# A change to a kernel

A Trainium2 kernel in Tile. Each change is traced through the code before it is run; then its result is given, and at the end why.

## The inputs

From the reference program:

~~~python
kernel_name = 'mk_conv_preact_d2_conv_nchw256_27b024'
~~~

The reference program's inputs, by name, type and shape:

~~~text
x: float32 [8, 256, 64, 64]
L0_conv_w1: float32 [32, 256]
L0_conv_b1: float32 [32]
L0_conv_w2: float32 [32, 256]
L0_conv_b2: float32 [32]
L0_conv_w3: float32 [256, 256]
L0_conv_b3: float32 [256]
L0_conv_bn1_g: float32 [320]
L0_conv_bn1_b: float32 [320]
L0_conv_bn1_m: float32 [320]
L0_conv_bn1_v: float32 [320]
L0_conv_cw1: float32 [32, 320]
L0_conv_bn2_g: float32 [32]
L0_conv_bn2_b: float32 [32]
L0_conv_bn2_m: float32 [32]
L0_conv_bn2_v: float32 [32]
L0_conv_cw2: float32 [288, 32]
L0_conv_cb2: float32 [288]
L1_conv_Wq: float32 [256, 256]
L1_conv_bq: float32 [256]
L1_conv_Wk: float32 [256, 256]
L1_conv_bk: float32 [256]
L1_conv_Wv: float32 [256, 256]
L1_conv_bv: float32 [256]
L1_conv_Wp: float32 [64, 2]
L1_conv_bp: float32 [64]
L1_conv_Wfc: float32 [2304, 256]
L1_conv_w1: float32 [256, 1, 3, 3]
L1_conv_w2: float32 [256, 1, 3, 3]
L1_conv_rate1: float32 []
L1_conv_rate2: float32 []
~~~

## The kernel

This version passes the check below.

~~~python
from contextlib import ExitStack
import numpy as np
import concourse.bass as bass
import concourse.tile as tile
from concourse import mybir
from concourse.masks import make_identity
from concourse._compat import with_exitstack
F32 = mybir.dt.float32
BF16 = mybir.dt.bfloat16
AF = mybir.ActivationFunctionType
ALU = mybir.AluOpType
AX = mybir.AxisListType
PSUM = bass.MemoryType.PSUM
DRAM = bass.MemoryType.DRAM
P = 128
C = 256
NCT = C // P
H = W = 64
HW = H * W
R = 8
BAND = R * W
NB = H // R
GN_EPS = 1e-5
BN_EPS = 1e-5
REL = 32
KK = 9
NG = P // REL
NTAP = KK * NCT
KT = (NTAP + NG - 1) // NG
HP = W + 2
HR = R + 2
HEADS = 4
HD = C // HEADS
KA = 7
PAD = KA // 2
WP = W + 2 * PAD
TQ = 8
NT = W // TQ
NQ = TQ * TQ
RP = R + 2 * PAD
KW = TQ + 2 * PAD
NKEY = KW * KW
CHUNK = R * KW
NPROB = 2 * CHUNK
KPIECE = R // 2
NEG = -1.0e30
AHEAD = NB + 3
AHEAD0 = 2 * NB + 4
STEPS = NCT * NT // 2
CB3, CBQ, CBK, CBP, CWP0, CWP1, CW1, CW2, CBV, CB2 = 0, 1, 2, 3, 4, 5, 6, 15, 24, 25
NCHAN = 34
PG, PB, PM, PV, PB21, PG2, PB2, PM2, PV2 = 0, 3, 6, 9, 12, 13, 14, 15, 16
NPAR = 17
RLOC, RR1, RR2 = 0, WP, WP + 1
NROW = WP + 2
def taps(first, last, i, j):
    r0, r1 = max(first, 1 - i), min(last, H + 1 - i)
    return r0, r1, max(0, 1 - j), min(W, W + 1 - j)
@with_exitstack
def conv_layers_kernel(ctx: ExitStack, tc: tile.TileContext, ins: dict, out: bass.AP):
    nc = tc.nc
    x_in = ins["x"]
    B = x_in.shape[0]
    const = ctx.enter_context(tc.tile_pool(name="const", bufs=1))
    def x_tile(name):
        return w0.tile([P, NCT, BAND], F32, tag="x", name=name, bufs=6)
    def load_x(b, i, use):
        t = x_tile(f"x_{use}_{b}_{i}")
        nc.sync.dma_start(
            out=t, in_=x_in[b].rearrange("(t p) n -> p t n", p=P)[:, :, i * BAND : (i + 1) * BAND]
        )
        return t
    def load(name, shape, src=None):
        t = const.tile(shape, F32, name=f"c_{name}")
        nc.scalar.dma_start(out=t, in_=ins[name] if src is None else src)
        return t
    gmat = load("gmat", [P, P])
    par = load("par", [P, NPAR])
    chan = load("chan", [P, NCT, NCHAN], ins["chan"].rearrange("(t p) n -> p t n", p=P))
    rowp = load("rowp", [P, NROW], ins["rowp"].partition_broadcast(P))
    w12 = load("w12", [P, NCT, P], ins["w12"].rearrange("(t p) n -> p t n", p=P))
    w3 = load("w3", [P, NCT, C], ins["w3"].rearrange("(t p) n -> p t n", p=P))
    c1 = load("c1", [P, 3, P])
    c2 = load("c2", [P, KT, P])
    wq = load("wq", [P, NCT, C], ins["wq"].rearrange("(t p) n -> p t n", p=P))
    wk = load("wk", [P, NCT, C], ins["wk"].rearrange("(t p) n -> p t n", p=P))
    wv = load("wv", [P, NCT, C], ins["wv"].rearrange("(t p) n -> p t n", p=P))
    wfc = const.tile([P, NCT, KK - 1, C], F32, name="c_wfc")
    wfc_in = ins["wfc"].rearrange("(t p) k n -> p t k n", p=P)
    nc.scalar.dma_start(out=wfc, in_=wfc_in[:, :, : KK - 1])
    ident = const.tile([P, P], F32, name="ident")
    make_identity(nc, ident)
    identb = const.tile([P, NQ], BF16, name="identb")
    maskb = const.tile([P, NKEY], BF16, name="maskb")
    with tc.tile_pool(name="setup", bufs=1) as setup:
        mask32 = setup.tile([P, NQ + NKEY], F32, name="mask32")
        nc.scalar.dma_start(out=mask32, in_=ins["mask"])
        nc.vector.tensor_copy(identb, mask32[:, :NQ])
        nc.vector.tensor_copy(maskb, mask32[:, NQ:])
    probs = [const.tile([P, 2, NPROB], F32, name=f"prob_{i}") for i in range(3)]
    for t in probs:
        nc.gpsimd.memset(t, 0.0)
    def rstd_(out_, var, eps):
        nc.vector.tensor_scalar(out_, var, eps, None, ALU.add)
        nc.scalar.activation(out_, out_, AF.Sqrt)
        nc.vector.reciprocal(out_, out_)
    bn1s = const.tile([P, 3], F32, name="bn1s")
    bn1b = const.tile([P, 3], F32, name="bn1b")
    bn2s = const.tile([P, 1], F32, name="bn2s")
    bn2b = const.tile([P, 1], F32, name="bn2b")
    for s, t, g, b_, m, v, n, p in (
        (bn1s, bn1b, PG, PB, PM, PV, 3, P),
        (bn2s, bn2b, PG2, PB2, PM2, PV2, 1, P),
    ):
        rstd_(s, par[:p, v : v + n], BN_EPS)
        nc.vector.tensor_mul(s, s, par[:p, g : g + n])
        nc.vector.tensor_mul(t, s, par[:p, m : m + n])
        nc.vector.tensor_sub(t, par[:p, b_ : b_ + n], t)
    with tc.tile_pool(name="last", bufs=1) as setup:
        last = setup.tile([P, NCT, 1, C], F32, name="last")
        nc.scalar.dma_start(out=last, in_=wfc_in[:, :, KK - 1 :])
        for kt in range(NCT):
            nc.vector.tensor_sub(wfc[:, kt], wfc[:, kt], last[:, kt].to_broadcast([P, KK - 1, C]))
    bq = const.tile([P, NCT], F32, name="bq")
    for ct in range(NCT):
        nc.vector.tensor_scalar(bq[:, ct : ct + 1], chan[:, ct, CBQ : CBQ + 1], HD**-0.5, None, ALU.mult)
    rate1, rate2 = rowp[:, RR1 : RR1 + 1], rowp[:, RR2 : RR2 + 1]
    nc.vector.tensor_scalar(wv, wv, rate1, None, ALU.mult)
    bv = const.tile([P, NCT], F32, name="bv")
    for ct in range(NCT):
        nc.vector.tensor_mul(bv[:, ct : ct + 1], chan[:, ct, CBV : CBV + 1], rate1)
    loc = rowp[:, RLOC : RLOC + WP]
    pecol = const.tile([P, WP], F32, name="pecol")
    perow = const.tile([P, WP], F32, name="perow")
    nc.vector.tensor_scalar(
        pecol, loc, chan[:, 0, CWP0 : CWP0 + 1], chan[:, 0, CBP : CBP + 1], ALU.mult, ALU.add
    )
    nc.vector.tensor_scalar(perow, loc, chan[:, 0, CWP1 : CWP1 + 1], None, ALU.mult)
    stat = ctx.enter_context(tc.tile_pool(name="stat", bufs=2))
    w0 = ctx.enter_context(tc.tile_pool(name="l0", bufs=2))
    w1 = ctx.enter_context(tc.tile_pool(name="l1", bufs=2))
    ps = ctx.enter_context(tc.tile_pool(name="ps", bufs=1, space=PSUM))
    dram = ctx.enter_context(tc.tile_pool(name="dram", bufs=3 * NB, space=DRAM))
    def bn_stats(st, xt, ct, i):
        nc.vector.bn_stats(st[:, ct, i, :], xt[:, ct, :])
    class Image:
        def __init__(self):
            self.x2, self.x3, self.h2, self.xc, self.x1 = {}, {}, {}, {}, {}
            self.yp, self.vc, self.vt, self.xr, self.pe = {}, {}, {}, {}, {}
            self.qb, self.kb, self.hid, self.sums = {}, {}, {}, {}
    images = [Image() for b in range(B)]
    place, later = [0], []
    def after(n, f):
        later.append((place[0] + n, f))
    def advance():
        place[0] += 1
        ready = [f for p, f in later if p <= place[0]]
        later[:] = [d for d in later if d[0] > place[0]]
        for f in ready:
            f()
    def gn_affine(st, name, done):
        mv = stat.tile([P, NCT, 2], F32, name=f"mv_{name}", tag="mv")
        for ct in range(NCT):
            nc.vector.bn_aggr(mv[:, ct, :], st[:, ct, :, :])
        mean, var = mv[:, :, 0], mv[:, :, 1]
        gm = stat.tile([P, NCT], F32, name=f"gm_{name}", tag="gm")
        d = stat.tile([P, NCT], F32, name=f"d_{name}", tag="d")
        sc = stat.tile([P, NCT], F32, name=f"sc_{name}", tag="sc")
        bi = stat.tile([P, NCT], F32, name=f"bi_{name}", tag="bi")
        def group_means(v, k):
            pg = ps.tile([P, NCT], F32, name=f"pg_{name}_{k}", tag="gen", bufs=5)
            nc.tensor.matmul(pg, gmat, v, start=True, stop=True)
            return pg
        def a1():
            pg = group_means(mean, 0)
            after(1, lambda: a2(pg))
        def a2(pg):
            nc.vector.tensor_copy(gm, pg)
            nc.vector.tensor_sub(d, mean, gm)
            nc.vector.tensor_mul(d, d, d)
            nc.vector.tensor_add(d, d, var)
            after(2, a3)
        def a3():
            pg = group_means(d, 1)
            after(1, lambda: a4(pg))
        def a4(pg):
            nc.vector.tensor_scalar(sc, pg, GN_EPS, None, ALU.add)
            after(1, a5)
        def a5():
            nc.scalar.activation(sc, sc, AF.Sqrt)
            after(2, a6)
        def a6():
            nc.vector.reciprocal(sc, sc)
            nc.vector.scalar_tensor_tensor(bi, gm, -1.0, sc, ALU.mult, ALU.mult)
            done(sc, bi)
        after(2, a1)
    def first_stats(b, i):
        im = images[b]
        if i == 0:
            im.st0 = stat.tile([P, NCT, NB, 6], F32, tag="st", name=f"st0_{b}")
        x = load_x(b, i, "s")
        def take():
            for ct in range(NCT):
                bn_stats(im.st0, x, ct, i)
        after(8, take)
    def scaled_weights(b):
        im = images[b]
        def scale(sc, bi):
            im.w12s = w0.tile([P, NCT, P], F32, tag="w12s", name=f"w12s_{b}", bufs=1)
            im.w3s = w0.tile([P, NCT, C], F32, tag="w3s", name=f"w3s_{b}", bufs=1)
            for kt in range(NCT):
                nc.vector.tensor_scalar(im.w12s[:, kt], w12[:, kt], sc[:, kt : kt + 1], None, ALU.mult)
                nc.vector.tensor_scalar(im.w3s[:, kt], w3[:, kt], sc[:, kt : kt + 1], None, ALU.mult)
            after(2, lambda: through(bi))
        def through(bi):
            pb = ps.tile([P, 1 + NCT], F32, tag="gen", name=f"pb_{b}", bufs=5)
            for m, w in enumerate((w12, w3[:, :, :P], w3[:, :, P:])):
                for kt in range(NCT):
                    nc.tensor.matmul(
                        pb[:, m : m + 1], w[:, kt], bi[:, kt : kt + 1], start=(kt == 0), stop=(kt == NCT - 1)
                    )
            after(1, lambda: biases(pb))
        def biases(pb):
            im.bias = w0.tile([P, 1 + NCT], F32, tag="bias", name=f"bias_{b}")
            nc.vector.tensor_add(im.bias[:, 0:1], pb[:, 0:1], par[:, PB21 : PB21 + 1])
            for ct in range(NCT):
                nc.vector.tensor_add(
                    im.bias[:, 1 + ct : 2 + ct], pb[:, 1 + ct : 2 + ct], chan[:, ct, CB3 : CB3 + 1]
                )
        gn_affine(im.st0, f"a{b}", scale)
    def small_maps(b, i):
        im = images[b]
        p12 = ps.tile([P, R, W], F32, tag="gen", name=f"p12_{b}_{i}", bufs=5)
        for kt in range(NCT):
            nc.tensor.matmul(p12, im.w12s[:, kt, :], im.xc[i][:, kt, :], start=(kt == 0), stop=(kt == NCT - 1))
        t = im.x2[i] = w0.tile([P, HR, W], F32, tag="x2", name=f"x2_{b}_{i}", bufs=3)
        bias = im.bias
        for q, (dst, src) in enumerate(((1, 0), (0, 0), (0, 1))):
            n = W - (q != 1)
            s = slice(32 * q, 32 * q + 32)
            nc.scalar.activation(
                t[s, 1 : 1 + R, dst : dst + n], p12[s, :, src : src + n], AF.Identity, bias=bias[s, 0:1]
            )
        nc.scalar.activation(t[96:128, 0:R, :], p12[96:128], AF.Identity, bias=bias[96:128, 0:1])
        nc.scalar.activation(t[0:32, 1 : 1 + R, 0:1], p12[0:32, :, 1:2], AF.Identity, bias=bias[0:32, 0:1])
        nc.scalar.activation(
            t[64:96, 1 : 1 + R, W - 1 : W], p12[64:96, :, W - 2 : W - 1], AF.Identity, bias=bias[64:96, 0:1]
        )
        if i == 0:
            nc.gpsimd.tensor_copy(t[0:96, 0, :], t[0:96, 2, :])
        else:
            nc.gpsimd.tensor_copy(t[0:96, 0, :], im.x2[i - 1][0:96, R, :])
            nc.gpsimd.tensor_copy(im.x2[i - 1][0:96, R + 1, :], t[0:96, 1, :])
        if i == NB - 1:
            nc.gpsimd.tensor_copy(t[0:96, R + 1, :], t[0:96, R - 1, :])
    def value_maps(b, i, mt):
        im = images[b]
        if mt == 0:
            t = im.x3[i] = w0.tile([P, NCT, HR, HP], F32, tag="x3", name=f"x3_{b}_{i}", bufs=3)
            nc.gpsimd.memset(t[:, :, :, 0:1], 0.0)
            nc.gpsimd.memset(t[:, :, :, HP - 1 : HP], 0.0)
            if i == 0:
                nc.gpsimd.memset(t[:, :, 0, 1 : 1 + W], 0.0)
            if i == NB - 1:
                nc.gpsimd.memset(t[:, :, HR - 1, 1 : 1 + W], 0.0)
        t = im.x3[i]
        p3 = ps.tile([P, R, W], F32, tag="gen", name=f"p3_{b}_{i}_{mt}", bufs=5)
        for kt in range(NCT):
            nc.tensor.matmul(
                p3, im.w3s[:, kt, mt * P : (mt + 1) * P], im.xc[i][:, kt, :],
                start=(kt == 0), stop=(kt == NCT - 1),
            )
        nc.scalar.activation(t[:, mt, 1 : 1 + R, 1 : 1 + W], p3, AF.Identity, bias=im.bias[:, 1 + mt : 2 + mt])
        if mt == NCT - 1 and i:
            nc.gpsimd.tensor_copy(t[:, :, 0, 1 : 1 + W], im.x3[i - 1][:, :, R, 1 : 1 + W])
            nc.gpsimd.tensor_copy(im.x3[i - 1][:, :, HR - 1, 1 : 1 + W], t[:, :, 1, 1 : 1 + W])
    def hidden_maps(b, i):
        im = images[b]
        hids = []
        def hidden(t):
            n = P if t == 0 else 96
            hid = w0.tile([P, R, W], F32, tag="hid", name=f"hid_{b}_{i}_{t}")
            nc.scalar.activation(
                hid[:n], im.x2[i][:n, t : t + R, :], AF.Relu, bias=bn1b[:n, t : t + 1], scale=bn1s[:n, t : t + 1]
            )
            hids.append(hid)
        def conv(t):
            n = P if t == 0 else 96
            if t == 0:
                im.ph = ps.tile([P, BAND], F32, tag="gen", name=f"ph_{b}_{i}", bufs=5)
            nc.tensor.matmul(im.ph, c1[:n, t, :], hids[t][:n], start=(t == 0), stop=(t == 2))
        def relu():
            im.h2[i] = w0.tile([P, BAND], F32, tag="h2", name=f"h2_{b}_{i}")
            nc.scalar.activation(im.h2[i], im.ph, AF.Relu, bias=bn2b, scale=bn2s)
        hidden(0)
        hidden(1)
        after(2, lambda: conv(0))
        after(3, lambda: conv(1))
        after(3, lambda: hidden(2))
        after(5, lambda: conv(2))
        after(6, relu)
    def tap_weights(b, i, s, alone):
        im = images[b]
        todo = []
        for g in range(min(NG, NTAP - NG * s)):
            k, ct = divmod(NG * s + g, NCT)
            q = slice(g * REL, (g + 1) * REL)
            pw = ps.tile([P, R, W], F32, tag="gen", name=f"pw_{b}_{i}_{ct}_{k}", bufs=5)
            nc.tensor.matmul(pw, c2[q, s, :], im.h2[i][q, :], start=True, stop=True)
            todo.append((k, ct, pw))
        def products(todo):
            for k, ct, pw in todo:
                vector = alone and ct
                if k:
                    prod = w0.tile([P, R, W], F32, tag="prod", name=f"prod_{b}_{i}_{ct}_{k}", bufs=4)
                elif vector:
                    prod = im.sums[ct] = ps.tile([P, R, W], F32, tag="acc", name=f"sum_{b}_{i}_{ct}")
                else:
                    prod = im.sums[ct] = w0.tile([P, R, W], F32, tag="sum", name=f"sum_{b}_{i}_{ct}", bufs=2)
                nc.vector.scalar_tensor_tensor(
                    prod, pw, chan[:, ct, CB2 + k : CB2 + k + 1],
                    im.x3[i][:, ct, k // 3 : k // 3 + R, k % 3 : k % 3 + W], ALU.add, ALU.mult,
                )
                total = im.sums[ct]
                engine = nc.vector if vector else nc.gpsimd
                if k:
                    engine.tensor_add(total, total, prod)
                if k == KK - 1:
                    xb = im.xc[i][:, ct, :]
                    engine.tensor_add(xb, total.rearrange("p r c -> p (r c)"), xb)
                    after(7, lambda ct=ct: take(ct))
        def take(ct):
            if i == 0 and ct == 0:
                im.st1 = stat.tile([P, NCT, NB, 6], F32, tag="st1", name=f"st1_{b}")
            bn_stats(im.st1, im.xc[i], ct, i)
            if ct == NCT - 1:
                t = im.x1[i] = dram.tile([P, NCT, BAND], F32, tag="x1", name=f"x1_{b}_{i}")
                nc.sync.dma_start(out=t, in_=im.xc[i])
        after(1, lambda: products(todo[:2]))
        if todo[2:]:
            after(2, lambda: products(todo[2:]))
    def norm_rows(b):
        im = images[b]
        def keep(sc, bi):
            im.sc, im.bi = sc, bi
        gn_affine(im.st1, f"b{b}", keep)
    def load_rows(b, i):
        im = images[b]
        yp = im.yp[i] = w1.tile([P, NCT, RP, WP], F32, tag="yp", name=f"yp_{b}_{i}", bufs=3)
        x1 = {j: im.x1[j].rearrange("p t (r c) -> p t r c", r=R) for j in range(max(i - 1, 0), min(i + 2, NB))}
        for ct in range(NCT):
            nc.sync.dma_start(out=yp[:, ct, PAD : PAD + R, PAD : PAD + W], in_=x1[i][:, ct])
            if i:
                nc.sync.dma_start(out=yp[:, ct, :PAD, PAD : PAD + W], in_=x1[i - 1][:, ct, R - PAD :])
            if i < NB - 1:
                nc.sync.dma_start(out=yp[:, ct, PAD + R :, PAD : PAD + W], in_=x1[i + 1][:, ct, :PAD])
    def normalise(b, i, ct):
        im = images[b]
        yp = im.yp[i]
        a = PAD if i == 0 else 0
        z = PAD + R if i == NB - 1 else RP
        v = yp[:, ct, a:z, PAD : PAD + W]
        nc.scalar.activation(v, v, AF.Identity, bias=im.bi[:, ct : ct + 1], scale=im.sc[:, ct : ct + 1])
        if ct < NCT - 1:
            return
        e = PAD + W - 1
        for d in range(1, PAD + 1):
            nc.gpsimd.tensor_copy(yp[:, :, a:z, PAD - d : PAD - d + 1], yp[:, :, a:z, PAD + d : PAD + d + 1])
            nc.gpsimd.tensor_copy(yp[:, :, a:z, e + d : e + d + 1], yp[:, :, a:z, e - d : e - d + 1])
        for d in range(1, PAD + 1):
            if i == 0:
                nc.gpsimd.tensor_copy(yp[:, :, PAD - d, :], yp[:, :, PAD + d, :])
            if i == NB - 1:
                nc.gpsimd.tensor_copy(yp[:, :, z - 1 + d, :], yp[:, :, z - 1 - d, :])
    def values(b, j, ct):
        im = images[b]
        yp, first = (im.yp[j], 0) if j < NB else (im.yp[j - 1], R)
        nr = min(R, WP - j * R)
        vc = im.vc[j, ct] = w1.tile([P, NT, CHUNK], F32, tag="vc", name=f"vc_{b}_{j}_{ct}")
        for a in range(0, nr, KPIECE):
            m = min(KPIECE, nr - a)
            pv = ps.tile([P, KPIECE, WP], F32, tag="gen", name=f"pv_{b}_{j}_{ct}_{a}", bufs=5)
            for kt in range(NCT):
                nc.tensor.matmul(
                    pv[:, :m], wv[:, kt, ct * P : (ct + 1) * P], yp[:, kt, first + a : first + a + m, :],
                    start=(kt == 0), stop=(kt == NCT - 1),
                )
            v = pv[:, :m, :KW]
            nc.scalar.copy(
                vc[:, :, a * KW : (a + m) * KW].rearrange("p t (r c) -> p t r c", c=KW),
                bass.AP(v.tensor, v.offset, [v.ap[0], (TQ, NT), v.ap[1], v.ap[2]]),
            )
    def value_tile(b, j, u):
        im = images[b]
        n = min(R, WP - j * R) * KW
        pvt = ps.tile([CHUNK, 2, C], F32, tag="gen", name=f"pvt_{b}_{j}_{u}", bufs=5)
        for g in range(2):
            for ct in range(NCT):
                nc.tensor.transpose(pvt[:n, g, ct * P : (ct + 1) * P], im.vc[j, ct][:, 2 * u + g, :n], ident)
        vt = im.vt[j, u] = w1.tile([CHUNK, 2, C], F32, tag="vt", name=f"vt_{b}_{j}_{u}", bufs=9)
        nc.scalar.copy(vt[:n], pvt[:n])
    def position(b, i):
        a = 0 if i == 0 else i * R + 2 * PAD
        n = (i + 1) * R + 2 * PAD - a
        pe = images[b].pe[i] = w1.tile([P, KW, WP], F32, tag="pe", name=f"pe_{b}_{i}", bufs=1)
        nc.gpsimd.tensor_add(
            pe[:, :n],
            pecol.unsqueeze(1).to_broadcast([P, n, WP]),
            perow[:, a : a + n].unsqueeze(2).to_broadcast([P, n, WP]),
        )
    def queries(b, i, ct):
        im = images[b]
        nm = f"{b}_{i}_{ct}"
        kb = im.kb[i, ct] = w1.tile([P, KW, WP], F32, tag="kb", name=f"kb_{nm}", bufs=3)
        if i:
            nc.gpsimd.tensor_copy(kb[:, : 2 * PAD], im.kb[i - 1, ct][:, R:])
        qb = im.qb[i, ct] = w1.tile([P, NT, TQ, TQ], F32, tag="qb", name=f"qb_{nm}")
        pq = ps.tile([P, R, W], F32, tag="gen", name=f"pq_{nm}", bufs=5)
        for kt in range(NCT):
            nc.tensor.matmul(
                pq, wq[:, kt, ct * P : (ct + 1) * P], im.yp[i][:, kt, PAD : PAD + R, PAD : PAD + W],
                start=(kt == 0), stop=(kt == NCT - 1),
            )
        nc.scalar.activation(
            qb.rearrange("p t r c -> p r t c"), pq.rearrange("p r (t c) -> p r t c", c=TQ),
            AF.Identity, bias=bq[:, ct : ct + 1], scale=HD**-0.5,
        )
    def keys(b, i, ct):
        im = images[b]
        first = 2 * PAD if i else 0
        kb, pe = im.kb[i, ct], im.pe[i]
        for a in range(first, KW, KPIECE):
            n = min(KPIECE, KW - a)
            pk = ps.tile([P, KPIECE, WP], F32, tag="gen", name=f"pk_{b}_{i}_{ct}_{a}", bufs=5)
            for kt in range(NCT):
                nc.tensor.matmul(
                    pk[:, :n], wk[:, kt, ct * P : (ct + 1) * P], im.yp[i][:, kt, a : a + n, :],
                    start=(kt == 0), stop=(kt == NCT - 1),
                )
            nc.vector.scalar_tensor_tensor(
                kb[:, a : a + n].rearrange("p r c -> p (r c)"), pk[:, :n].rearrange("p r c -> p (r c)"),
                chan[:, ct, CBK : CBK + 1], pe[:, a - first : a - first + n].rearrange("p r c -> p (r c)"),
                ALU.add, ALU.add,
            )
    half = [slice(0, HD), slice(HD, P)]
    turn = [0]
    def score_tile(nm):
        return ps.tile([P, 2, 512], F32, tag="sco", name=f"sco_{nm}")
    def scores(b, i, ct, m):
        im = images[b]
        qb, kb = im.qb[i, ct], im.kb[i, ct]
        nm = f"{b}_{i}_{ct}_{m}"
        sco = score_tile(nm)
        for t in range(2):
            for h in range(2):
                nc.tensor.matmul(sco[half[t], h, :NKEY], identb[half[h]], maskb[half[h]], start=True, stop=False)
        for t in range(2):
            for h in range(2):
                c0 = (2 * m + t) * TQ
                nc.tensor.matmul(
                    sco[half[t], h, :NKEY], qb[half[h], 2 * m + t].rearrange("p r c -> p (r c)"),
                    kb[half[h], :, c0 : c0 + KW], start=False, stop=True,
                )
        nmax = w1.tile([P, 2], F32, tag="nmax", name=f"nmax_{nm}", bufs=4)
        nc.vector.tensor_reduce(nmax, sco[:, :, :NKEY], AX.X, ALU.max, negate=True)
        return sco, nmax
    def exponentials(nm, sco, nmax):
        prob = probs[turn[0] % len(probs)]
        turn[0] += 1
        tot = w1.tile([P, 2], F32, tag="tot", name=f"tot_{nm}", bufs=4)
        for h in range(2):
            nc.scalar.activation(
                prob[:, h, :NKEY], sco[:, h, :NKEY], AF.Exp, bias=nmax[:, h : h + 1], accum_out=tot[:, h : h + 1]
            )
        return prob, tot
    def probabilities(prob, tot):
        nc.vector.reciprocal(tot, tot)
        for h in range(2):
            nc.scalar.activation(prob[:, h, :NKEY], prob[:, h, :NKEY], AF.Copy, scale=tot[:, h : h + 1])
    def transposed(nm, prob):
        ptp = ps.tile([CHUNK, 2, 2, P], F32, tag="gen", name=f"ptp_{nm}", bufs=5)
        for h in range(2):
            for ch in range(2):
                nc.tensor.transpose(ptp[:, h, ch], prob[:, h, ch * CHUNK : (ch + 1) * CHUNK], ident)
        pt = w1.tile([CHUNK, 2, 2, P], F32, tag="pt", name=f"pt_{nm}")
        nc.scalar.copy(pt, ptp)
        return pt
    def weighted_values(b, i, ct, m, pt, sco):
        im = images[b]
        po = sco[:, 0, 256 : 256 + 2 * NQ].rearrange("p (r c) -> p r c", r=R)
        for t in range(2):
            for ch in range(2):
                n = min(R, WP - (i + ch) * R) * KW
                for h in range(2):
                    nc.tensor.matmul(
                        po[half[h], :, t * TQ : (t + 1) * TQ],
                        im.vt[i + ch, m][:n, t, (2 * ct + h) * HD : (2 * ct + h + 1) * HD],
                        pt[:n, h, ch, t * NQ : (t + 1) * NQ],
                        start=(ch == 0), stop=(ch == 1),
                    )
        return po
    def add_values(b, i, ct, m, po):
        x = images[b].xr[i][:, ct].rearrange("p (r c) -> p r c", r=R)[:, :, 2 * m * TQ : 2 * (m + 1) * TQ]
        nc.vector.scalar_tensor_tensor(x, po, bv[:, ct : ct + 1], x, ALU.add, ALU.add)
    def depthwise_begin(b, i, ct):
        im = images[b]
        r0 = i * R
        nm = f"{b}_{i}_{ct}"
        yp = im.yp[i]
        lo, hi = (r0 + 1 if i else 0), min(r0 + R + 1, H)
        hid = im.hid[i, ct] = w1.tile([P, R + 2, W], F32, tag="hid1", name=f"hid1_{nm}", bufs=3)
        if i:
            nc.scalar.copy(hid[:, 0:2], im.hid[i - 1, ct][:, R : R + 2])
        for ra0, rb0 in ((lo, lo + 1), (lo + 1, hi)) if i == 0 else ((lo, hi),):
            acc = ps.tile([P, R, W], F32, tag="acc", name=f"acc1_{nm}_{ra0}")
            nc.scalar.activation(
                acc[:, : rb0 - ra0], yp[:, ct, PAD + ra0 - r0 : PAD + rb0 - r0, PAD : PAD + W], AF.Copy,
                scale=chan[:, ct, CW1 + 4 : CW1 + 5],
            )
            def tap(k, acc=acc, ra0=ra0, rb0=rb0):
                ra, rb, ca, cb = taps(ra0, rb0, k // 3, k % 3)
                o = acc[:, ra - ra0 : rb - ra0, ca:cb]
                dr, dc = k // 3 - 1 + PAD - r0, k % 3 - 1 + PAD
                nc.vector.scalar_tensor_tensor(
                    o, yp[:, ct, ra + dr : rb + dr, ca + dc : cb + dc],
                    chan[:, ct, CW1 + k : CW1 + k + 1], o, ALU.mult, ALU.add,
                )
            def relu(acc=acc, ra0=ra0, rb0=rb0):
                nc.scalar.activation(hid[:, ra0 - r0 + 1 : rb0 - r0 + 1, :], acc[:, : rb0 - ra0], AF.Relu)
            ks = [k for k in range(KK) if k != 4 and taps(ra0, rb0, k // 3, k % 3)[0] < taps(ra0, rb0, k // 3, k % 3)[1]]
            if rb0 < hi:
                for k in ks:
                    tap(k)
                relu()
        return [lambda k=k: tap(k) for k in ks], relu
    def depthwise_middle(b, i, ct):
        r0 = i * R
        hid = images[b].hid[i, ct]
        acc = ps.tile([P, R, W], F32, tag="acc", name=f"acc2_{b}_{i}_{ct}")
        nc.scalar.activation(acc, hid[:, 1 : R + 1, :], AF.Copy, scale=chan[:, ct, CW2 + 4 : CW2 + 5])
        def tap(k):
            ra, rb, ca, cb = taps(r0, r0 + R, k // 3, k % 3)
            o = acc[:, ra - r0 : rb - r0, ca:cb]
            dr, dc = k // 3 - r0, k % 3 - 1
            nc.vector.scalar_tensor_tensor(
                o, hid[:, ra + dr : rb + dr, ca + dc : cb + dc],
                chan[:, ct, CW2 + k : CW2 + k + 1], o, ALU.mult, ALU.add,
            )
        return [lambda k=k: tap(k) for k in range(KK) if k != 4], acc
    def depthwise_end(b, i, ct, acc):
        oc = w1.tile([P, BAND], F32, tag="oc", name=f"oc_{b}_{i}_{ct}")
        nc.scalar.activation(oc, acc.rearrange("p r c -> p (r c)"), AF.Copy, scale=rate2)
        return oc
    def branch_weights(b, i, ct, m, j, ex):
        pf = ps.tile([P, R, W], F32, tag="gen", name=f"pf_{b}_{i}_{ct}_{m}_{j}", bufs=5)
        for kt in range(NCT):
            nc.tensor.matmul(
                pf, wfc[:, kt, 2 * m + j, ct * P : (ct + 1) * P],
                images[b].yp[i][:, kt, PAD : PAD + R, PAD : PAD + W],
                start=(kt == 0), stop=(kt == NCT - 1),
            )
        nc.scalar.activation(ex[:, j].rearrange("p (r c) -> p r c", r=R), pf, AF.Exp)
    def dynamic_sum(b, i, ct, ex, oc):
        tot = ex[:, 1]
        xr = images[b].xr[i]
        nc.gpsimd.tensor_add(tot, tot, ex[:, 0])
        rec = w1.tile([P, BAND], F32, tag="rec", name=f"rec_{b}_{i}_{ct}", bufs=1)
        n = BAND // 2
        def quotient():
            nc.vector.tensor_scalar(tot, tot, 1.0, 1.0e37, ALU.add, ALU.min)
            nc.vector.reciprocal(rec[:, :n], tot[:, :n])
            after(2, second)
        def second():
            nc.vector.reciprocal(rec[:, n:], tot[:, n:])
            after(2, weigh)
        def weigh():
            nc.gpsimd.tensor_mul(tot, tot, rec)
            nc.gpsimd.tensor_mul(oc, oc, tot)
            nc.gpsimd.tensor_add(xr[:, ct], xr[:, ct], oc)
            if ct == NCT - 1:
                after(6, store)
        def store():
            nc.sync.dma_start(
                out=out[b].rearrange("(t p) n -> p t n", p=P)[:, :, i * BAND : (i + 1) * BAND], in_=xr
            )
        after(5, quotient)
    def beside(g, s):
        b, i = divmod(g, NB)
        bn, inx = divmod(g + 1, NB)
        mid, end = [], []
        if g >= 0:
            if s == 2:
                mid.append(lambda: queries(b, i, 1))
            if s == 3:
                mid.append(lambda: keys(b, i, 1))
        if 0 <= g + 1 < B * NB:
            if s == 5:
                mid.append(lambda: position(bn, inx))
            if s == 6:
                mid.append(lambda: queries(bn, inx, 0))
            if s == 7:
                mid.append(lambda: keys(bn, inx, 0))
        if g >= 0 and i < NB - 1:
            if s in (4, 5):
                mid.append(lambda: values(b, i + 2, s - 4))
            if s in (6, 7):
                end.append(lambda: value_tile(b, i + 2, s - 6))
        if g > 0 and i and s in (0, 1):
            mid.append(lambda: value_tile(b, i + 1, s + 2))
        if i == NB - 1 and 0 <= b + 1 < B:
            if s in (4, 5):
                mid.append(lambda: values(b + 1, 0, s - 4))
            if s in (6, 7):
                end.append(lambda: value_tile(b + 1, 0, 2 * s - 12))
                end.append(lambda: value_tile(b + 1, 0, 2 * s - 11))
        if g >= 0 and i == 0:
            if s == 0:
                mid += [lambda: values(b, 1, 0), lambda: values(b, 1, 1), lambda: value_tile(b, 1, 0)]
                end.append(lambda: value_tile(b, 1, 1))
            if s == 1:
                mid += [lambda: value_tile(b, 1, 2), lambda: value_tile(b, 1, 3)]
        nxt = [(b, i + 2, 0)] if g >= 0 and i + 2 < NB else []
        if i == NB - 1 and 0 <= b + 1 < B:
            nxt = [(b + 1, 0, 0), (b + 1, 1, 1)]
        for bb, ii, d in nxt:
            if s == d:
                end.append(lambda bb=bb, ii=ii: load_rows(bb, ii))
            if s in (d + 1, d + 2):
                end.append(lambda bb=bb, ii=ii, d=d: normalise(bb, ii, s - d - 1))
        if 0 <= g + AHEAD < B * NB:
            bq_, iq = divmod(g + AHEAD, NB)
            if s == 0:
                mid.append(lambda: small_maps(bq_, iq))
                end.append(lambda: value_maps(bq_, iq, 0))
            if s == 1:
                mid.append(lambda: value_maps(bq_, iq, 1))
        if 0 <= g + AHEAD - 1 < B * NB:
            bp_, ip = divmod(g + AHEAD - 1, NB)
            if s == 1:
                mid.append(lambda: hidden_maps(bp_, ip))
            if s >= STEPS - KT:
                end.append(lambda: tap_weights(bp_, ip, s - STEPS + KT, g < -1))
        return mid, end
    def steer(g, s):
        b, i = divmod(g, NB)
        if s == 2 and i == NB - 2 and 0 <= b + 1 < B:
            norm_rows(b + 1)
        n = g + AHEAD + 1
        if s == 2 and n % NB == 0 and 0 < n < B * NB:
            scaled_weights(n // NB)
        if s == 3 and g + AHEAD0 < B * NB:
            first_stats(*divmod(g + AHEAD0, NB))
        if s == 5 and 0 <= g + 1 < B * NB:
            bn, inx = divmod(g + 1, NB)
            xr = images[bn].xr[inx] = x_tile(f"xr_{bn}_{inx}")
            nc.sync.dma_start(out=xr, in_=images[bn].x1[inx])
        if s == 6 and 0 <= g + 1 + AHEAD < B * NB:
            bn, inx = divmod(g + 1 + AHEAD, NB)
            images[bn].xc[inx] = load_x(bn, inx, "c")
    with tc.manual_schedule():
        for r in range(AHEAD0 - AHEAD):
            first_stats(*divmod(r, NB))
            for _ in range(8):
                advance()
        images[0].xc[0] = load_x(0, 0, "c")
        scaled_weights(0)
        for _ in range(20):
            advance()
        before = conv = None
        for g in range(-AHEAD, B * NB):
            b, i = divmod(g, NB)
            for s in range(STEPS):
                ct, m = divmod(s, NT // 2)
                mid, end = beside(g, s)
                steer(g, s)
                if g >= 0:
                    nm = f"{b}_{i}_{ct}_{m}"
                    sco, nmax = scores(b, i, ct, m)
                    if before is not None:
                        pt = transposed(nm, before[-1])
                    prob, tot = exponentials(nm, sco, nmax)
                advance()
                if g >= 0:
                    ex, exb = w1.tile([P, 2, BAND], F32, tag="ex", name=f"ex_{nm}", bufs=3), ex if m else None
                    branch_weights(b, i, ct, m, 0, ex)
                    probabilities(prob, tot)
                    if m in (0, 2):
                        todo = list(conv[0])
                    for _ in range(2):
                        todo.pop(0)()
                advance()
                for f in mid:
                    f()
                advance()
                if g >= 0:
                    for _ in range(2 if m % 2 == 0 else len(todo)):
                        todo.pop(0)()
                    if before is not None:
                        add_values(*before[:-1], weighted_values(*before[:-1], pt, sco))
                    before = (b, i, ct, m, prob)
                advance()
                if g >= 0:
                    branch_weights(b, i, ct, m, 1, ex)
                    if exb is not None:
                        after(4, lambda ex=ex, exb=exb: nc.gpsimd.tensor_add(ex, ex, exb))
                    if m == 1:
                        conv[1]()
                        conv = depthwise_middle(b, i, ct)
                    if m == NT // 2 - 1:
                        oc = depthwise_end(b, i, ct, conv[1])
                        after(4, lambda a=(b, i, ct, ex, oc): dynamic_sum(*a))
                if s % 4 == 3 and 0 <= (g * NCT + ct + 1) < B * NB * NCT:
                    gn, cn = divmod(g * NCT + ct + 1, NCT)
                    conv = depthwise_begin(*divmod(gn, NB), cn)
                advance()
                for f in end:
                    f()
                advance()
        sco = score_tile("end")
        add_values(*before[:-1], weighted_values(*before[:-1], transposed("end", before[-1]), sco))
        for _ in range(40):
            advance()
def _layout(inputs):
    a = {k.replace("L0_conv_", "a_").replace("L1_conv_", "b_"): np.asarray(v) for k, v in inputs.items()}
    f = np.float32
    arr = {"x": a["x"].reshape(a["x"].shape[0], C, HW)}
    arr["w12"] = np.concatenate([a["a_w2"].T] * 3 + [a["a_w1"].T], axis=1)
    arr["w3"] = a["a_w3"].T
    def branch(v):
        o = np.zeros((P, 3) + v.shape[1:], f)
        u = v[REL:].reshape((REL, 3, 3) + v.shape[1:])
        o[:96] = np.moveaxis(u, 2, 0).reshape((96, 3) + v.shape[1:])
        o[96:, 0] = v[:REL]
        return o
    arr["c1"] = np.concatenate([branch(a["a_cw1"].T)] * NG, axis=-1)
    par = np.zeros((P, NPAR), f)
    for at, n in ((PG, "g"), (PB, "b"), (PM, "m"), (PV, "v")):
        par[:, at : at + 3] = branch(a[f"a_bn1_{n}"])
    par[:, PB21] = np.concatenate([a["a_b2"]] * 3 + [a["a_b1"]])
    for at, n in ((PG2, "g"), (PB2, "b"), (PM2, "m"), (PV2, "v")):
        par[:, at] = np.tile(a[f"a_bn2_{n}"], NG)
    arr["par"] = par
    c2 = np.repeat(a["a_cw2"].reshape(REL, KK, REL), C // REL, axis=0).transpose(2, 1, 0)
    c2 = np.append(c2.reshape(REL, NTAP, P), np.zeros((REL, NG * KT - NTAP, P), f), axis=1)
    arr["c2"] = np.concatenate([c2[:, g::NG] for g in range(NG)])
    chan = np.zeros((C, NCHAN), f)
    chan[:, CB3] = a["a_b3"]
    chan[:, CB2 : CB2 + KK] = np.repeat(a["a_cb2"].reshape(REL, KK), C // REL, axis=0)
    chan[:, CBQ] = a["b_bq"]
    chan[:, CBK] = a["b_bk"]
    chan[:, CBV] = a["b_bv"]
    chan[:, CBP] = np.tile(a["b_bp"], HEADS)
    chan[:, CWP0 : CWP0 + 2] = np.tile(a["b_Wp"], (HEADS, 1))
    chan[:, CW1 : CW1 + KK] = a["b_w1"].reshape(C, KK)
    chan[:, CW2 : CW2 + KK] = a["b_w2"].reshape(C, KK)
    arr["chan"] = chan
    arr["wq"], arr["wk"], arr["wv"] = a["b_Wq"].T, a["b_Wk"].T, a["b_Wv"].T
    arr["wfc"] = a["b_Wfc"].reshape(C, KK, C)[:, [0, 1, 2, 3, 5, 6, 7, 8, 4]].transpose(2, 1, 0)
    loc = np.pad(np.linspace(-1.0, 1.0, W, dtype=f), PAD, mode="reflect")
    arr["rowp"] = np.concatenate(
        [loc, a["b_rate1"].reshape(1), a["b_rate2"].reshape(1)]
    )
    arr["gmat"] = np.kron(np.eye(P // 8, dtype=f), np.full((8, 8), 0.125, f))
    q, k = np.arange(NQ), np.arange(NKEY)
    dr = k[None] // KW - q[:, None] // TQ
    dc = k[None] % KW - q[:, None] % TQ
    inside = (dr >= 0) & (dr < KA) & (dc >= 0) & (dc < KA)
    mask = np.concatenate([np.eye(NQ, dtype=f), np.where(inside, 0.0, NEG).astype(f)], axis=1)
    arr["mask"] = np.tile(mask, (2, 1))
    return {n: np.ascontiguousarray(v) for n, v in arr.items()}
def kernel(**inputs):
    import concourse.bacc as bacc
    from concourse.bass_utils import run_bass_kernel_spmd
    arrays = _layout(inputs)
    nc = bacc.Bacc("TRN2", target_bir_lowering=False, num_devices=1)
    aps = {
        n: nc.dram_tensor(f"in_{n}", a.shape, mybir.dt.from_np(a.dtype), kind="ExternalInput").ap()
        for n, a in arrays.items()
    }
    shape = arrays["x"].shape
    out = nc.dram_tensor("out_x", shape, F32, kind="ExternalOutput").ap()
    with tile.TileContext(nc) as tc:
        conv_layers_kernel(tc, aps, out)
    r = run_bass_kernel_spmd(nc, [{f"in_{n}": a for n, a in arrays.items()}], core_ids=[0])
    return r.results[0]["out_x"].reshape(shape[0], C, H, W)
~~~

## The check

Each version is built for the chip and then run in the instruction-level simulator with its race detector on. The run must end, and the outputs must be finite and agree with the reference within bounds. A version can fail by a data race, a semaphore race, a deadlock, NaN or inf, wrong values, a read of memory that it has not written, or a refusal by the build. The simulator fills memory that was never written with NaN and refuses most reads of bytes that still belong to an earlier tile. Tile gives a tile its slot at its first write; tiles of one tag take their slots in the order in which the code first writes them, while other ready work may be reordered; a deadlock over slots is found when the kernel is built.

## Change 1, to the kernel above

~~~diff
--- before.py
+++ after.py
@@ -44,9 +44,10 @@
 NPROB = 2 * CHUNK
 KPIECE = R // 2
 NEG = -1.0e30
-AHEAD = NB + 3
-AHEAD0 = 2 * NB + 4
+AHEAD = NB + 4
+AHEAD0 = AHEAD + NB + 1
 STEPS = NCT * NT // 2
+TAPS_AT = (2, 3, 4, 6, 7)
 CB3, CBQ, CBK, CBP, CWP0, CWP1, CW1, CW2, CBV, CB2 = 0, 1, 2, 3, 4, 5, 6, 15, 24, 25
 NCHAN = 34
 PG, PB, PM, PV, PB21, PG2, PB2, PM2, PV2 = 0, 3, 6, 9, 12, 13, 14, 15, 16
@@ -62,17 +63,21 @@
     x_in = ins["x"]
     B = x_in.shape[0]
     const = ctx.enter_context(tc.tile_pool(name="const", bufs=1))
-    def x_tile(name):
-        return w0.tile([P, NCT, BAND], F32, tag="x", name=name, bufs=6)
+    def x_tile(use, b, i):
+        bufs = {"xs": 1, "xc": 4, "xr": 2}[use]
+        return w0.tile([P, NCT, BAND], F32, tag=use, name=f"{use}_{b}_{i}", bufs=bufs)
     def load_x(b, i, use):
-        t = x_tile(f"x_{use}_{b}_{i}")
+        t = x_tile(use, b, i)
         nc.sync.dma_start(
             out=t, in_=x_in[b].rearrange("(t p) n -> p t n", p=P)[:, :, i * BAND : (i + 1) * BAND]
         )
         return t
-    def load(name, shape, src=None):
+    late = []
+    def load(name, shape, src=None, now=True):
         t = const.tile(shape, F32, name=f"c_{name}")
-        nc.scalar.dma_start(out=t, in_=ins[name] if src is None else src)
+        late.append(lambda: nc.scalar.dma_start(out=t, in_=ins[name] if src is None else src))
+        if now:
+            late.pop()()
         return t
     gmat = load("gmat", [P, P])
     par = load("par", [P, NPAR])
@@ -82,21 +87,15 @@
     w3 = load("w3", [P, NCT, C], ins["w3"].rearrange("(t p) n -> p t n", p=P))
     c1 = load("c1", [P, 3, P])
     c2 = load("c2", [P, KT, P])
-    wq = load("wq", [P, NCT, C], ins["wq"].rearrange("(t p) n -> p t n", p=P))
-    wk = load("wk", [P, NCT, C], ins["wk"].rearrange("(t p) n -> p t n", p=P))
-    wv = load("wv", [P, NCT, C], ins["wv"].rearrange("(t p) n -> p t n", p=P))
-    wfc = const.tile([P, NCT, KK - 1, C], F32, name="c_wfc")
+    wq = load("wq", [P, NCT, C], ins["wq"].rearrange("(t p) n -> p t n", p=P), now=False)
+    wk = load("wk", [P, NCT, C], ins["wk"].rearrange("(t p) n -> p t n", p=P), now=False)
+    wv = load("wv", [P, NCT, C], ins["wv"].rearrange("(t p) n -> p t n", p=P), now=False)
     wfc_in = ins["wfc"].rearrange("(t p) k n -> p t k n", p=P)
-    nc.scalar.dma_start(out=wfc, in_=wfc_in[:, :, : KK - 1])
+    wfc = load("wfc", [P, NCT, KK - 1, C], wfc_in[:, :, : KK - 1], now=False)
     ident = const.tile([P, P], F32, name="ident")
     make_identity(nc, ident)
     identb = const.tile([P, NQ], BF16, name="identb")
     maskb = const.tile([P, NKEY], BF16, name="maskb")
-    with tc.tile_pool(name="setup", bufs=1) as setup:
-        mask32 = setup.tile([P, NQ + NKEY], F32, name="mask32")
-        nc.scalar.dma_start(out=mask32, in_=ins["mask"])
-        nc.vector.tensor_copy(identb, mask32[:, :NQ])
-        nc.vector.tensor_copy(maskb, mask32[:, NQ:])
     probs = [const.tile([P, 2, NPROB], F32, name=f"prob_{i}") for i in range(3)]
     for t in probs:
         nc.gpsimd.memset(t, 0.0)
@@ -116,16 +115,10 @@
         nc.vector.tensor_mul(s, s, par[:p, g : g + n])
         nc.vector.tensor_mul(t, s, par[:p, m : m + n])
         nc.vector.tensor_sub(t, par[:p, b_ : b_ + n], t)
-    with tc.tile_pool(name="last", bufs=1) as setup:
-        last = setup.tile([P, NCT, 1, C], F32, name="last")
-        nc.scalar.dma_start(out=last, in_=wfc_in[:, :, KK - 1 :])
-        for kt in range(NCT):
-            nc.vector.tensor_sub(wfc[:, kt], wfc[:, kt], last[:, kt].to_broadcast([P, KK - 1, C]))
     bq = const.tile([P, NCT], F32, name="bq")
     for ct in range(NCT):
         nc.vector.tensor_scalar(bq[:, ct : ct + 1], chan[:, ct, CBQ : CBQ + 1], HD**-0.5, None, ALU.mult)
     rate1, rate2 = rowp[:, RR1 : RR1 + 1], rowp[:, RR2 : RR2 + 1]
-    nc.vector.tensor_scalar(wv, wv, rate1, None, ALU.mult)
     bv = const.tile([P, NCT], F32, name="bv")
     for ct in range(NCT):
         nc.vector.tensor_mul(bv[:, ct : ct + 1], chan[:, ct, CBV : CBV + 1], rate1)
@@ -141,6 +134,20 @@
     w1 = ctx.enter_context(tc.tile_pool(name="l1", bufs=2))
     ps = ctx.enter_context(tc.tile_pool(name="ps", bufs=1, space=PSUM))
     dram = ctx.enter_context(tc.tile_pool(name="dram", bufs=3 * NB, space=DRAM))
+    def layer1_loads():
+        mask32 = w1.tile([P, NQ + NKEY], F32, tag="oc", name="mask32")
+        last = w1.tile([P, NCT, 1, C], F32, tag="rec", name="last", bufs=1)
+        nc.scalar.dma_start(out=mask32, in_=ins["mask"])
+        for f in late:
+            f()
+        nc.scalar.dma_start(out=last, in_=wfc_in[:, :, KK - 1 :])
+        def first():
+            nc.vector.tensor_copy(identb, mask32[:, :NQ])
+            nc.vector.tensor_copy(maskb, mask32[:, NQ:])
+            nc.vector.tensor_scalar(wv, wv, rate1, None, ALU.mult)
+        def difference(kt):
+            nc.vector.tensor_sub(wfc[:, kt], wfc[:, kt], last[:, kt].to_broadcast([P, KK - 1, C]))
+        return [first, lambda: difference(0), lambda: difference(1)]
     def bn_stats(st, xt, ct, i):
         nc.vector.bn_stats(st[:, ct, i, :], xt[:, ct, :])
     class Image:
@@ -198,7 +205,7 @@
         im = images[b]
         if i == 0:
             im.st0 = stat.tile([P, NCT, NB, 6], F32, tag="st", name=f"st0_{b}")
-        x = load_x(b, i, "s")
+        x = load_x(b, i, "xs")
         def take():
             for ct in range(NCT):
                 bn_stats(im.st0, x, ct, i)
@@ -233,7 +240,7 @@
         p12 = ps.tile([P, R, W], F32, tag="gen", name=f"p12_{b}_{i}", bufs=5)
         for kt in range(NCT):
             nc.tensor.matmul(p12, im.w12s[:, kt, :], im.xc[i][:, kt, :], start=(kt == 0), stop=(kt == NCT - 1))
-        t = im.x2[i] = w0.tile([P, HR, W], F32, tag="x2", name=f"x2_{b}_{i}", bufs=3)
+        t = im.x2[i] = w0.tile([P, HR, W], F32, tag="x2", name=f"x2_{b}_{i}", bufs=2)
         bias = im.bias
         for q, (dst, src) in enumerate(((1, 0), (0, 0), (0, 1))):
             n = W - (q != 1)
@@ -290,15 +297,15 @@
                 im.ph = ps.tile([P, BAND], F32, tag="gen", name=f"ph_{b}_{i}", bufs=5)
             nc.tensor.matmul(im.ph, c1[:n, t, :], hids[t][:n], start=(t == 0), stop=(t == 2))
         def relu():
-            im.h2[i] = w0.tile([P, BAND], F32, tag="h2", name=f"h2_{b}_{i}")
+            im.h2[i] = w0.tile([P, BAND], F32, tag="h2", name=f"h2_{b}_{i}", bufs=1)
             nc.scalar.activation(im.h2[i], im.ph, AF.Relu, bias=bn2b, scale=bn2s)
         hidden(0)
-        hidden(1)
-        after(2, lambda: conv(0))
-        after(3, lambda: conv(1))
-        after(3, lambda: hidden(2))
-        after(5, lambda: conv(2))
-        after(6, relu)
+        after(2, lambda: hidden(1))
+        after(3, lambda: conv(0))
+        after(4, lambda: hidden(2))
+        after(5, lambda: conv(1))
+        after(7, lambda: conv(2))
+        after(8, relu)
     def tap_weights(b, i, s, alone):
         im = images[b]
         todo = []
@@ -310,24 +317,26 @@
             todo.append((k, ct, pw))
         def products(todo):
             for k, ct, pw in todo:
-                vector = alone and ct
-                if k:
+                vector = alone and ct and k <= KK // 2
+                fresh = k == 0 or alone and ct and k == KK // 2 + 1
+                if not fresh:
                     prod = w0.tile([P, R, W], F32, tag="prod", name=f"prod_{b}_{i}_{ct}_{k}", bufs=4)
                 elif vector:
-                    prod = im.sums[ct] = ps.tile([P, R, W], F32, tag="acc", name=f"sum_{b}_{i}_{ct}")
+                    prod = im.sums[ct] = ps.tile([P, R, W], F32, tag="acc", name=f"sum_{b}_{i}_{ct}_{k}")
                 else:
-                    prod = im.sums[ct] = w0.tile([P, R, W], F32, tag="sum", name=f"sum_{b}_{i}_{ct}", bufs=2)
+                    prod = im.sums[ct] = w0.tile([P, R, W], F32, tag="sum", name=f"sum_{b}_{i}_{ct}_{k}", bufs=2)
                 nc.vector.scalar_tensor_tensor(
                     prod, pw, chan[:, ct, CB2 + k : CB2 + k + 1],
                     im.x3[i][:, ct, k // 3 : k // 3 + R, k % 3 : k % 3 + W], ALU.add, ALU.mult,
                 )
                 total = im.sums[ct]
                 engine = nc.vector if vector else nc.gpsimd
-                if k:
+                if not fresh:
                     engine.tensor_add(total, total, prod)
-                if k == KK - 1:
+                if k == KK - 1 or vector and k == KK // 2:
                     xb = im.xc[i][:, ct, :]
                     engine.tensor_add(xb, total.rearrange("p r c -> p (r c)"), xb)
+                if k == KK - 1:
                     after(7, lambda ct=ct: take(ct))
         def take(ct):
             if i == 0 and ct == 0:
@@ -634,12 +643,10 @@
                 end.append(lambda: value_maps(bq_, iq, 0))
             if s == 1:
                 mid.append(lambda: value_maps(bq_, iq, 1))
-        if 0 <= g + AHEAD - 1 < B * NB:
-            bp_, ip = divmod(g + AHEAD - 1, NB)
-            if s == 1:
-                mid.append(lambda: hidden_maps(bp_, ip))
-            if s >= STEPS - KT:
-                end.append(lambda: tap_weights(bp_, ip, s - STEPS + KT, g < -1))
+        if 0 <= g + AHEAD - 1 < B * NB and s == 4:
+            end.append(lambda: hidden_maps(*divmod(g + AHEAD - 1, NB)))
+        if 0 <= g + AHEAD - 2 < B * NB and s in TAPS_AT:
+            end.append(lambda: tap_weights(*divmod(g + AHEAD - 2, NB), TAPS_AT.index(s), g < 0))
         return mid, end
     def steer(g, s):
         b, i = divmod(g, NB)
@@ -652,17 +659,19 @@
             first_stats(*divmod(g + AHEAD0, NB))
         if s == 5 and 0 <= g + 1 < B * NB:
             bn, inx = divmod(g + 1, NB)
-            xr = images[bn].xr[inx] = x_tile(f"xr_{bn}_{inx}")
+            xr = images[bn].xr[inx] = x_tile("xr", bn, inx)
             nc.sync.dma_start(out=xr, in_=images[bn].x1[inx])
         if s == 6 and 0 <= g + 1 + AHEAD < B * NB:
             bn, inx = divmod(g + 1 + AHEAD, NB)
-            images[bn].xc[inx] = load_x(bn, inx, "c")
+            images[bn].xc[inx] = load_x(bn, inx, "xc")
     with tc.manual_schedule():
         for r in range(AHEAD0 - AHEAD):
             first_stats(*divmod(r, NB))
             for _ in range(8):
                 advance()
-        images[0].xc[0] = load_x(0, 0, "c")
+        images[0].xc[0] = load_x(0, 0, "xc")
+        for n, f in enumerate(layer1_loads()):
+            after(4 * STEPS * (3 + n), f)
         scaled_weights(0)
         for _ in range(20):
             advance()
@@ -693,10 +702,10 @@
                     f()
                 advance()
                 if g >= 0:
+                    if before is not None:
+                        add_values(*before[:-1], weighted_values(*before[:-1], pt, sco))
                     for _ in range(2 if m % 2 == 0 else len(todo)):
                         todo.pop(0)()
-                    if before is not None:
-                        add_values(*before[:-1], weighted_values(*before[:-1], pt, sco))
                     before = (b, i, ct, m, prob)
                 advance()
                 if g >= 0:
~~~

### Trace

1. Hunks in order.
 - `AHEAD` 11 to 12; `AHEAD0` 20 to 12+8+1 = 21; new `TAPS_AT`.
 - Tag `x` (6 bufs) splits into `xs` 1, `xc` 4, `xr` 2.
 - `load` can defer its DMA through `late`; wq, wk, wv and wfc are deferred.
 - The `setup` and `last` pools go. mask32 takes tag `oc` and last takes tag `rec`, in `layer1_loads`.
 - x2 goes from 3 bufs to 2, and h2 from 2 to 1. The hidden chain is respaced to offsets 0, 2, 3, 4, 5, 7, 8.
 - `products` splits the ct=1 sum between a PSUM `acc` tile (k 0..4) and an SBUF `sum` tile (k 5..8).
 - hidden_maps moves to s=4, one g after small_maps. The taps move to s in (2,3,4,6,7), two g after.
 - `add_values` moves before the depthwise taps.

2. Clock. Each s has six `advance()` calls and each g has 48. Write Ts for the place at the start of step s. The `end` list runs at Ts+5. Band k: small_maps at g=k-12 T0+2; hidden_maps at g=k-11 T4+5; taps at g=k-10, T2+5, T3+5, T4+5, T6+5, T7+5.

3. Deferred loads. In `load`, each lambda closes over its own call's `t`, and `late.pop()()` runs the entry just appended, since no immediate load follows a deferred one. The three functions run 96, 128 and 160 places after place 72. The loop starts at place 92, so all are issued by g=-10 or so. The first readers are `values(0,0,0)` at g=-1 (wv) and the scores at g=0 (identb, maskb); wfc is read from g=0. Every read follows its write in code. mask32 has 260 floats against oc's 512; last has 512 against rec's 512. Both are released long before the first oc or rec.

4. Space. x grows from 24 KiB to 28 KiB, x2 loses 2560 bytes and h2 loses 2048, so the pools shrink by 512 bytes. Two scoped pools also disappear. No refusal for space comes from here.

5. xs with one slot. The prologue load for r is followed by eight advances, and the eighth runs `take`, so the next load comes after the last read. In the loop there are 48 places between loads. Image n's last band loads at g=n-14 s=3, and its stats are taken before `scaled_weights` at g=n-13 s=2. That closes.

6. xc with four slots. xc_k loads at g=k-13 s=6. The last tap's products run at g=k-9 place U, and `take` at U+7. xc_{k+4} loads at g=k-9 s=6, place U+36, after the last access. `norm_rows` for image n runs at g=n-2, U+12; its last band n+7 is taken at that g's U+7. Closed by `after(7, ...)`.

7. xr with two slots. dynamic_sum for ct=1 runs at next-g U+2, quotient U+7, second U+9, weigh U+11, store U+17. xr_{k+2} is loaded at g=k+1 s=5, U+30. Fine.

8. x2 with two slots. x2_{k+2} starts at g=k-10 T0+2. x2_k's last read is `hidden(2)` at g=k-11 T4+9. The halo from band k+1 is written at g=k-11 s=0, before hidden_maps. x3 with three slots: its last products are at g=k-9 U, and x3_{k+3} is first written at U+5. Both hold.

9. Split sum. For alone and ct=1, k=0 is fresh in PSUM. k=1..4 add on VectorE with one PSUM tensor input (total) and one SBUF input, which the Trainium skill's PSUM page allows. k=4 adds it into xb, k=5 is fresh in SBUF, and k=8 adds that with gpsimd, SBUF only. The terms are complete. At g=-1 the acc tile is finished at T4+6, and `depthwise_begin(0,0)` starts at T7+4, so the single acc slot is free.

10. gen, five slots. At T2+5 a3's pg plus four pw makes five, and a4 runs ahead of the products. At T3+5 pb plus four pw is again five. ph is first written at T5+2; up to its relu at T6+1 the others are two pv, one pf and one ptp, so five in all. In written order this fits exactly.

11. hid, two slots: conv(0) at +3 reads hid0 before hidden(2) at +4 takes its slot. Fine.

12. h2 with one slot: is h2_k finished before h2_{k+1} is first written? For band k+1, hidden_maps runs at g=k-10 T4+5. `after(8, relu)` puts the write at T4+13, which is T6+1. Band k's taps in that same g are at T2+5, T3+5, T4+5, T6+5 and T7+5, and each runs `nc.tensor.matmul(pw, c2[q, s, :], im.h2[i][q, :], ...)`. Indices 3 and 4 therefore read h2_k after h2_{k+1} is to be written. First trip: g=-10, k=0. h2_1 wants the only slot at s=6 while h2_0 still has six matmuls to come (four at s=6, two at s=7). The lifetimes overlap, and `bufs=1` cannot hold both. The old default of two would have.

13. Can reordering rescue it? The relu must wait for matmuls placed after it. In strict written order under `tc.manual_schedule()`, this is a stop at once. If only each engine's own order is kept, g=-10 could go on, because PE there needs nothing from later ACT work. At g=-1 it cannot. Behind the blocked relu on ACT stand the pq evacuation from `queries(0,0,0)` at s=6 and the `nc.scalar.copy(vt[:n], pvt[:n])` copies of value_tile. ph, pq and two pvt hold four of the five gen slots before the four pw of T6+5, and they are freed only by ACT. PE then never reaches the tap matmuls that would free h2_0's successor. The Trainium skill describes ScalarE's queue as strict FIFO, so issued work cannot overtake. Only a scheduler free to move ACT work past the relu would escape; how `manual_schedule` treats that is not in the printed lines.

14. Moved `add_values`: the depthwise taps touch acc, and it touches sco and xr. `before` is still reassigned afterwards. No new hazard.

15. Weighing. Everything but h2 closes. The h2 fault starts at band 1, before any output, and shows as a slot wait that cannot be met. Tile tracks the release by all accessors, so stale data is not the expected form. The forecast is a deadlock over slots, found at build; the remaining doubt is whether the scheduler may reorder past the blocked relu.

Verdict before the run: it deadlocks (chance of passing: 12 in 100).

### Result

The version deadlocked.

~~~text
DeadlockException: Deadlock detected!
Tile h2_1_2_1737 (needed by I-1738, InstActivation from kernel.py::301) is waiting for a slot of tag 'h2' of pool 'l0' (bufs=1); all of that tag's slots are held by h2_1_1_1546.
Tile pvt_0_0_3_1813 (needed by I-1814, InstMatmult from kernel.py::408) is waiting for a slot of tag 'gen' of pool 'ps' (bufs=5); all of that tag's slots are held by ph_1_2_1718, pq_0_0_0_1741, pvt_0_0_0_1745, pvt_0_0_1_1752, pvt_0_0_2_1806.
If the tiles on a line above must be live at the same time, raise bufs= for their tag or give some of them another tag.
  line 791, in kernel: with tile.TileContext(nc) as tc:
~~~

## Trying a fix

Step 12 found this: h2_1_2 waits with `bufs=1` held by h2_1_1, at g=-1 as step 13 foresaw; the full gen line follows from it. The relu must come after the T7+5 taps. Starting the hidden chain at s=6 supplies that and keeps one slot.

~~~diff
--- before.py
+++ after.py
@@ -644,5 +644,5 @@
             if s == 1:
                 mid.append(lambda: value_maps(bq_, iq, 1))
-        if 0 <= g + AHEAD - 1 < B * NB and s == 4:
+        if 0 <= g + AHEAD - 1 < B * NB and s == 6:
             end.append(lambda: hidden_maps(*divmod(g + AHEAD - 1, NB)))
         if 0 <= g + AHEAD - 2 < B * NB and s in TAPS_AT:
~~~

The relu moves to the next T0+1, after the T7+5 taps of the old band and before T2+5. hidden(2) reads x2 at T7+3, before its slot is taken at T0+2. The new risk is gen: ph now lives from T7+2 to T0+1, but the four pw of T6+5 are consumed by T7+1, so ph meets two pw and one short-lived tile, four of five. No space is added. A fault hidden so far remains possible. Chance of passing: 86 in 100.

The patched version passed the check.

The pass bears out the forecast: with the hidden chain started at s=6 the build ends and the check holds, though the patched version was not run on a chip. The patch cures the fault for the check and keeps one `h2` slot. It gives up the overlap of a band's relu with the previous band's last taps. The default of two slots is another place to mend, at 2048 bytes. No run tested the change's other hunks alone.

## Why change 1 failed

The rule, from the message and the check's text: a tile takes its slot at its first write, so with `bufs=1` a tag's next first write waits for the last use of the tile before it. Where the code puts that use after the write, the build can go on only while the use needs nothing that is stuck behind the waiting write.

Before the change `h2` had the pool's default of two slots. The timing protected it as well: `hidden_maps` ran at s=1, its relu at s=2, and the same band's taps filled s=3 to s=7 of that g.

On a chip. The build stops while the instructions are being ordered, so no program exists and nothing reaches a chip.

The trace in hindsight. Steps 12 and 13 decided it: six matmuls after the relu, and the closed ring with `gen` at g=-1.

Step 15 is false in "The h2 fault starts at band 1": lifetimes overlap from there, but the stop comes only at band 10, whose h2 waits for band 9's.

Step 13 is off in "that would free h2_0's successor": at g=-1 the holder is `h2_1_1`. It also leaves out the fifth `gen` slot, which ends with `pvt_0_0_2`; the refused tile is `pvt_0_0_3`. Since tiles of one tag are first written in code order, the four `pw` of T6+5 and the `pk` tiles of `keys(0, 0, 0)` had already passed through that fifth slot. So PE did reach the T6+5 tap matmuls; the ones it never reached are the two of T7+5, which stand behind `pvt_0_0_3`.

Step 3 gives a wrong reason in "since no immediate load follows a deferred one": `late.pop()` takes the last entry, so an immediate load would run its own DMA in any order of the calls. Its conclusion holds.

The failing result settles step 13's doubt: the builder did not move ScalarE work past the blocked relu, and it did let earlier bands go on. The patched version needs neither behaviour for `h2`, since the relu is written after the taps.

To carry over. When a software pipeline is respaced and a tag's `bufs` is cut in the same change, compare each tile's last read with the next tile's first write, then follow what queues behind the blocked write on its engine and whether the releasing reads need slots which that queue must free.
